# A change to a kernel

A Trainium2 kernel in raw Bass. Each change is traced through the code before it is run; then its result is given, and at the end why.

## The inputs

From the reference program:

~~~python
kernel_name = 'mk_gnn_preln_d2_gnn_r32_8db48f'
~~~

The reference program's inputs, by name, type and shape:

~~~text
x: float32 [625, 512]
src: int32 [10000]
dst: int32 [10000]
edge_type_3: int32 [10000]
node_type_3: int32 [625]
L0_gnn_W_rel: float32 [3, 512, 512]
L0_gnn_b_rel: float32 [3, 512]
L0_gnn_W_self: float32 [3, 512, 512]
L0_gnn_b_self: float32 [3, 512]
L1_gnn_W_qkv: float32 [1536, 512]
L1_gnn_b_qkv: float32 [1536]
L1_gnn_W_ff: float32 [512, 512]
L1_gnn_b_ff: float32 [512]
~~~

## The kernel

This version passes the check below. Parts that the changes do not touch are left out, as marked.

~~~python
from contextlib import ExitStack
import concourse.bass as bass
from concourse import mybir
F32 = mybir.dt.float32
F32R = mybir.dt.float32r
F16 = mybir.dt.float16
F8 = mybir.dt.float8e4
I32 = mybir.dt.int32
ALU = mybir.AluOpType
ACT = mybir.ActivationFunctionType
AX = mybir.AxisListType
P = 128
BIG = 1.0e30
EPS = 1e-5
EXACT16 = 2048
def gnn_kernel(nc, x_d, src_d, dst_d, etype_d, ntype_d, wrel_d, brel_d, wself_d, bself_d,
               wqkv_d, bqkv_d, wff_d, bff_d, out_d):
    N, D = x_d.shape
    E = src_d.shape[0]
    R = wrel_d.shape[0]
    T = wself_d.shape[0]
    DK = 64
    H = D // DK
    KD = D // P
    NT = -(-N // P)
    NP = NT * P
    LAST = N - (NT - 1) * P
    EL = 125
    EC = E // EL
    WIN = 32
    NW = NP // WIN
    G = 6
    HALF = NP // 2
    NWT = R + T
    SCALE = float(DK) ** -0.5
    NS, NPR = 3, 6
    assert (N, D, E, R, T) == (625, 512, 10000, 3, 3) and EC * EL == E
    with ExitStack() as ctx:
        def sb(name, shape, dt):
            return ctx.enter_context(nc.sbuf_tensor(name, shape, dt))
        def sem(name):
            return ctx.enter_context(nc.semaphore(name))
        xs = sb("xs", [P, NT, D], F32)
        ident = sb("ident", [P, P], F32)
        ident16 = sb("ident16", [P, P], F16)
        b0 = sb("b0", [R + T, D], F32)
        bv_rows = sb("bv_rows", [P, D], F32)
        bff_rows = sb("bff_rows", [P, D], F32)
        ybuf = sb("ybuf", [P, 2, D], F32)
        edges_i = sb("edges_i", [EC, 3, EL], I32)
        edge_keys = sb("edge_keys", [P, 2, 96], F32)
        ntype_i = sb("ntype_i", [NT, P], I32)
        ntype_f = sb("ntype_f", [NT, P], F32)
        type_mask = sb("type_mask", [P, NT, T], F32)
        mask6 = sb("mask6", [P, NT, R + T], F16)
        sel6 = sb("sel6", [P, R, R + T], F16)
        cnt6 = sb("cnt6", [R + T, NP], F32)
        bqkv_r = sb("bqkv_r", [3 * KD, P], F32)
        bqk = sb("bqk", [P, 2 * KD], F32)
        chunk_mm = sb("chunk_mm", [EC, 2], F32)
        win_iota = sb("win_iota", [NW, 2], F32)
        c_iota = sb("c_iota", [NW, 2, EC], F32)
        cover = sb("cover", [NW, 3, EC], F32)
        win_c = sb("win_c", [NW, 4], F32)
        bounds = sb("bounds", [1, 3, 32], I32)
        bounds_f = sb("bounds_f", [1, 4, 32], F32)
        stats = sb("stats", [P, NT, 6], F32)
        mv = sb("mv", [P, 2, NT, 2], F32)
        rstd = sb("rstd", [P, 2, NT, 2], F32)
        warm = sb("warm", [P, 2], F32)
        shift = sb("shift", [P, 2, NT], F32)
        eps_c = sb("eps_c", [P, 1], F32)
        mask_add = sb("mask_add", [P, NT, NP], F32)
        neg_max = sb("neg_max", [P, NT, H], F32)
        denom = sb("denom", [P, NT, H], F32)
        recip = sb("recip", [P, 2, H], F32)
        norm = sb("norm", [P, 2, H], F32)
        Z_BYTES = 2 * KD * NP * 4
        W_BYTES = 2 * KD * D * 4
        RAW_BYTES = KD * D * 4
        ctx.enter_context(nc.sbuf_tensor("arena", [P, 167936 // 4], F32))
        arena0 = nc.sbuf_base - 167936
        def place(name, offset, shape, dt):
            return nc.alloc_sbuf_tensor_at(name, shape, dt, offset=arena0 + offset)
# ... lines 85 to 95 left out
        adjT = place("adjT", o_r4 + 10240, [P, NT, R, NP], F16)
        adjT_res = place("adjT_res", o_r4 + 29440, [P, NT, R, NP], F8)
# ... lines 98 to 106 left out
        wffT = place("wffT", o_r4 + 49152, [P, 2, KD, D], F32R)
        q_st = place("q_st", o_z0, [P, H, NP], F32R)
        k_hi = place("k_hi", o_z0 + 20480, [P, H, NP], F32R)
        k_lo = place("k_lo", o_z0 + 40960, [P, H, NP], F32R)
        v_sb = place("v_sb", o_z0 + 61440, [P, NT, D], F32)
        qk_f = place("qk_f", o_ss, [P, 2, NP], F32)
        s_sb = place("s_sb", o_r4, [P, NS, NP], F32)
        p_sb = place("p_sb", o_r4 + 7680, [P, NPR, NP], F32)
        pT = place("pT", o_z1, [P, NT * H, P], F32)
        msg_f = place("msg_f", o_r4 + 23040, [P, KD, P], F32)
        r_sb = place("r_sb", o_r4 + 25088, [P, KD, P], F32)
        msgT = place("msgT", o_r4 + 27136, [P, 2, 2, KD, P], F32R)
        banks = ctx.enter_context(nc.psum_tensor("banks", [P, 8, 512], F32))
        s_fill = sem("s_fill")
        s_edges = sem("s_edges")
        s_nodes = sem("s_nodes")
        s_x = sem("s_x")
        s_bias = sem("s_bias")
        s_raw = [sem("s_raw0"), sem("s_raw1")]
        s_keys = sem("s_keys")
        s_prep = sem("s_prep")
        s_chain = sem("s_chain")
        s_src = [sem("s_src0"), sem("s_src1")]
        s_dst = [sem("s_dst0"), sem("s_dst1")]
        s_slot = [sem("s_slot0"), sem("s_slot1")]
        s_win = sem("s_win")
        s_adj = sem("s_adj")
        s_res = sem("s_res")
# ... lines 135 to 140 left out
        s_whi = sem("s_whi")
        s_wlo = sem("s_wlo")
        s_unit = sem("s_unit")
        s_uhi = sem("s_uhi")
        s_ufree = sem("s_ufree")
# ... lines 146 to 175 left out
        for it in range(2, NT):
# ... lines 177 to 182 left out
        def z_units(r):
            return [("z", r, dt, half) for dt in range(KD) for half in range(2)]
        schedule = [u for u in [("cnt", 1, 0)] + z_units(0) + z_units(1) if u not in first_half]
        for it in range(NT):
# ... lines 187 to 189 left out
        for it in range(NT):
            schedule += [("gemm", 1, it)] + wt_units[3 * it:3 * it + 3]
        schedule += [("wt", 3, 0), ("wt", 3, 1)]
        for it in range(NT):
# ... lines 194 to 204 left out
        def bank(u):
            return banks[:, 5 + number[u] % 3, :]
        def used_weights(eng, q):
            if q < T:
                eng.wait_ge(s_unit, number[("self", q, NT - 1)] + 1)
            else:
                eng.wait_ge(s_gemm, q - T + 1)
# ... lines 212 to 214 left out
        def m_cols(part):
            return (0, 4 * P) if part == 0 else (4 * P, P)
        TURN, PV, RB, FF, FF_STEP = 3.2, 2.8, 10.8, 2.2, 0.3
# ... lines 218 to 221 left out
        for f, at in enumerate(turn_at):
# ... lines 223 to 225 left out
        for it in range(NT):
            msg_at = max(pv_at[(it + 1) * KD - 1], it * H + RB) + 0.1
            placed += [((it + 1) * H, "norm", it), (it * H + RB, "rb", it)]
            placed += [(msg_at, "msg", it * KD + a) for a in range(KD)]
            placed += [(msg_at + FF + FF_STEP * kt, "ff", it * KD + kt) for kt in range(KD)]
            placed.append((msg_at + FF + FF_STEP * (KD - 1) + 0.1, "out", it))
        attention = [(kind, n) for _, kind, n in sorted(placed, key=lambda step: step[0])]
        KCOPY = [(a, hh) for a in range(KD) for hh in range(2)]
        KCOPY_DVE = [(a, 1) for a in range(KD - 2, KD)]
        KCOPY_POOL = [c for c in KCOPY if c not in KCOPY_DVE]
        def split_count(n):
            return 4 * min(n, KD) + 2 * max(n - KD, 0)
        WINDOW_CHUNKS, BOUNDS, EDGE_KEYS, MASKS, BIASES = 6, 9, 10, 14, 16
        block = ctx.enter_context(nc.Block())
        @block.sync
        def _(sp):
            for k, arr in ((1, dst_d), (2, etype_d), (0, src_d)):
                sp.dma_start(edges_i[:, k, :], arr.rearrange("(c p) -> c p", p=EL)).then_inc(s_edges, 16)
            sp.wait_ge(s_fill, 2)
            sp.dma_start(xs[:, 0:NT - 1, :], x_d[0:(NT - 1) * P, :].rearrange("(t p) d -> p t d", p=P)
                         ).then_inc(s_x, 16)
            sp.dma_start(xs[0:LAST, NT - 1, :], x_d[(NT - 1) * P:N, :]).then_inc(s_x, 16)
            for q in range(NWT + 4):
                if q >= 2 and q - 2 < NWT:
                    sp.wait_ge(s_wlo, KD * (q - 1))
                elif q >= 2:
                    sp.wait_ge(s_unit, number[("wt", q - 2 - NWT, KD - 1)] + 1)
                if q < T:
                    w = wself_d[q].rearrange("(k p) n -> p k n", p=P)
                elif q < NWT:
                    w = wrel_d[q - T].rearrange("(k p) n -> p k n", p=P)
                elif q < NWT + 3:
                    w = wqkv_d[(q - NWT) * D:(q - NWT + 1) * D, :].rearrange("(k p) n -> p k n", p=P)
                else:
                    w = wff_d.rearrange("(k p) n -> p k n", p=P)
                sp.dma_start(raw[q % 2][:], w).then_inc(s_raw[q % 2], 16)
            for it in range(NT):
                rows = P if it < NT - 1 else LAST
                sp.wait_ge(s_fin, it + 1)
                sp.dma_start(out_d[it * P:it * P + rows, :], ybuf[0:rows, it % 2, :]).then_inc(s_out[it % 2], 16)
            sp.wait_ge(s_out[0], 16 * -(-NT // 2))
            sp.wait_ge(s_out[1], 16 * (NT // 2))
        @block.gpsimd
        def _(pool):
            nc.gpsimd.memset(ntype_i[:], 0).then_inc(s_fill, 1)
            nc.gpsimd.memset(xs[:, NT - 1, :], 0.0).then_inc(s_fill, 1)
            nc.gpsimd.memset(ident[:], 0.0).then_inc(s_fill, 1)
            pool.wait_ge(s_fill, 3)
            nc.gpsimd.affine_select(out=ident[:], in_=ident[:], compare_op=ALU.not_equal, fill=1.0, base=0,
                                    pattern=[[-1, P]], channel_multiplier=1).then_inc(s_fill, 1)
            nc.gpsimd.iota(win_iota[:], [[WIN, 2]], base=0, channel_multiplier=WIN,
                           allow_small_or_imprecise_dtypes=True).then_inc(s_fill, 1)
            nc.gpsimd.iota(c_iota[:, 0, :], [[1, EC]], base=1, channel_multiplier=0,
                           allow_small_or_imprecise_dtypes=True).then_inc(s_fill, 1)
            nc.gpsimd.iota(c_iota[:, 1, :], [[-1, EC]], base=EC, channel_multiplier=0,
                           allow_small_or_imprecise_dtypes=True).then_inc(s_fill, 1)
            nc.gpsimd.memset(edge_keys[:], -1.0).then_inc(s_fill, 1)
            nc.gpsimd.iota(iota[:], [[1, R * NP]], base=0, channel_multiplier=0,
                           allow_small_or_imprecise_dtypes=True).then_inc(s_fill, 1)
            pool.wait_ge(s_fill, 4)
            nc.gpsimd.tensor_copy(ident16[:], ident[:]).then_inc(s_fill, 1)
            nc.gpsimd.memset(sel6[:], 0.0).then_inc(s_fill, 1)
            nc.gpsimd.memset(mask6[:], 0.0).then_inc(s_fill, 1)
            nc.gpsimd.memset(eps_c[:], EPS).then_inc(s_fill, 1)
            pool.wait_ge(s_fill, 11)
            for r in range(R):
                nc.gpsimd.memset(sel6[:, r, r:r + 1], 1.0).then_inc(s_fill, 1)
            def weights_lo(q, kt):
                pool.wait_ge(s_whi, q + 1)
                nc.gpsimd.tensor_tensor(w_hl[q % 2][:, 1, kt], raw[q % 2][:, kt],
                                        w_hl[q % 2][:, 0, kt].bitcast(F32), ALU.subtract).then_inc(s_wlo, 1)
            pieces = {0: [(0, 0), (0, 1)], 1: [(0, 2), (0, 3)]}
            for q, w0 in ((1, 2), (2, 6), (3, 11)):
                for kt in range(KD):
                    pieces[w0 + kt] = [(q, kt)]
            for w in range(NW):
                for q, kt in pieces.get(w, []):
                    weights_lo(q, kt)
                if 8 <= w < 8 + NT:
                    it = w - 8
                    pool.wait_ge(s_h16hi, it + 1)
                    nc.gpsimd.tensor_tensor(h16[:, 1, it, :], in0[:, it, :], h16[:, 0, it, :], ALU.subtract
                                            ).then_inc(s_h16lo, 1)
            for kt in range(KD):
                weights_lo(4, kt)
            for n, u in enumerate(m_units):
                _, it, part = u
                c0, cn = m_cols(part)
                pool.wait_ge(s_ln, n + 1)
                pool.wait_ge(s_ufree, number[u] + 1)
                nc.gpsimd.tensor_tensor(mask_add[:, it, c0:c0 + cn], mask_add[:, it, c0:c0 + cn],
                                        mlog[:, n % 2, 0:cn], ALU.subtract).then_inc(s_mask, 1)
            for kt in range(KD):
                weights_lo(5, kt)
            for it in range(NT):
                pool.wait_ge(s_bias, 80)
                pool.wait_ge(s_y, it + 1)
                nc.gpsimd.tensor_tensor(xs[:, it, :], xs[:, it, :], bff_rows[:], ALU.add).then_inc(s_xb, 1)
            pool.wait_ge(s_xb, NT)
            for n, (a, hh) in enumerate(KCOPY_POOL):
                pool.wait_ge(s_qk, split_count(a + 1))
                if n:
                    pool.wait_ge(s_kcl, n)
                me, other = 64 * hh, 64 - 64 * hh
                nc.gpsimd.tensor_copy(k_lo[other:other + 64, 2 * a + hh, :],
                                      k_lo[me:me + 64, 2 * a + hh, :].bitcast(F32)).then_inc(s_kcl, 1)
            pool.wait_ge(s_kcl, len(KCOPY_POOL))
            for n in range(NT * KD):
                it, a = divmod(n, KD)
                pool.wait_ge(s_mhi, n + 1)
                nc.gpsimd.tensor_tensor(msgT[:, it % 2, 1, a], msg_f[:, a], msgT[:, it % 2, 0, a].bitcast(F32),
                                        ALU.subtract).then_inc(s_mlo, 1)
        @block.scalar
        def _(act):
            act.wait_ge(s_fill, 1)
            act.dma_start(ntype_i[0:NT - 1, :], ntype_d[0:(NT - 1) * P].rearrange("(t p) -> t p", p=P)
                          ).then_inc(s_nodes, 16)
            act.dma_start(ntype_i[NT - 1:NT, 0:LAST], ntype_d[(NT - 1) * P:N].rearrange("(t p) -> t p", t=1)
                          ).then_inc(s_nodes, 16)
            act.dma_start(b0[0:R, :], brel_d).then_inc(s_bias, 16)
            act.dma_start(b0[R:R + T, :], bself_d).then_inc(s_bias, 16)
            act.dma_start(bqkv_r[:], bqkv_d.rearrange("(o p) -> o p", p=P)).then_inc(s_bias, 16)
            act.dma_start(bv_rows[:], bqkv_d[2 * D:3 * D].partition_broadcast(P)).then_inc(s_bias, 16)
            act.dma_start(bff_rows[:], bff_d.partition_broadcast(P)).then_inc(s_bias, 16)
            def weights_hi(q):
                act.wait_ge(s_raw[q % 2], 16 * (q // 2 + 1))
                if q >= 2:
                    used_weights(act, q - 2)
                nc.scalar.activation(w_hl[q % 2][:, 0], raw[q % 2][:], ACT.Copy).then_inc(s_whi, 1)
            def standard_deviation(layer, t0, t1, count):
                act.wait_ge(s_var, count)
                nc.scalar.activation(rstd[:, layer, t0:t1, 0], mv[:, layer, t0:t1, 1], ACT.Sqrt,
                                     bias=eps_c[:]).then_inc(s_std, 1)
            def store_window(w):
                act.wait_ge(s_win, w + 1)
                nc.scalar.activation(adjT[:, :, :, w * WIN:(w + 1) * WIN],
                                     banks[:, w % 2, 0:NT * R * WIN].rearrange("p (t r i) -> p t r i", t=NT, r=R),
                                     ACT.Copy).then_inc(s_adj, 1)
            act.wait_ge(s_fill, 16)
            nc.scalar.activation(warm[:, 0:1], eps_c[:], ACT.Sqrt)
            weights_hi(0)
            standard_deviation(0, 0, NT, 1)
            act.wait_ge(s_factor, 1)
            def rows0(it):
                nc.scalar.activation(in0[:, it, :], xs[:, it, :], ACT.Relu, bias=shift[:, 0, it:it + 1],
                                     scale=rstd[:, 0, it, 1:2]).then_inc(s_y0, 1)
            def h16_hi(it):
                act.wait_ge(s_y0, it + 1)
                nc.scalar.activation(h16[:, 0, it, :], in0[:, it, :], ACT.Copy).then_inc(s_h16hi, 1)
            for it in range(NT):
                rows0(it)
            def unit_part(u):
                kind = u[0]
                if kind not in ("hT", "z", "wt", "h2T", "q", "k"):
                    return
                act.wait_ge(s_unit, number[u] + 1)
                if kind == "hT":
                    it = u[1]
                    ins = nc.scalar.activation(hT[:, 0, :, it * P:(it + 1) * P],
                                               bank(u).rearrange("p (k i) -> p k i", k=KD), ACT.Copy)
                elif kind == "h2T":
                    it = u[1]
                    ins = nc.scalar.activation(h2T[:, 0, :, it * P:(it + 1) * P],
                                               bank(u).rearrange("p (k i) -> p k i", k=KD), ACT.Relu)
                elif kind == "z":
                    _, r, dt, half = u
                    if u == ("z", 0, 0, 0):
                        act.wait_ge(s_h16lo, NT)
                    ins = nc.scalar.activation(zT[r % 2][:, 0, dt, half * HALF:(half + 1) * HALF],
                                               bank(u)[:, 0:HALF], ACT.Copy)
                elif kind == "wt":
                    _, g, kt = u
                    if u == ("wt", 0, 0):
                        act.wait_ge(s_mask, len(m_units))
                    to = wqkvT[:, 0, kt, g * D:(g + 1) * D] if g < 3 else wffT[:, 0, kt, :]
                    ins = nc.scalar.activation(to, bank(u), ACT.Copy)
                else:
                    _, a, half = u
                    n = a if kind == "k" else KD + a
                    if n == 0:
                        act.wait_ge(s_keys, BIASES)
                    if n >= 2:
                        act.wait_ge(s_qk, split_count(n - 1))
                    ins = nc.scalar.activation(qk_f[:, n % 2, half * HALF:(half + 1) * HALF], bank(u)[:, 0:HALF],
                                               ACT.Identity, bias=bqk[:, n:n + 1],
                                               scale=-SCALE if kind == "q" else 1.0)
                ins.then_inc(s_uhi, 1)
            w_at = {3: 1, 6: 2, 11: 3, 16: 4}
            for w in range(NW):
                if w >= 1:
                    for u in side[w - 1]:
                        unit_part(u)
                store_window(w)
                if w in w_at:
                    weights_hi(w_at[w])
                if 8 <= w < 8 + NT:
                    h16_hi(w - 8)
            for u in side[NW - 1]:
                unit_part(u)
            n_ln = 0
            for u in schedule:
                if u == ("z", 2, 0, 0):
                    weights_hi(5)
# ... lines 429 to 459 left out
                if u[0] == "q" and u[2] == 1:
                    a = u[1]
                    act.wait_ge(s_uhi, act_done[u])
                    for hh in range(2):
                        me = 64 * hh
                        nc.scalar.activation(q_st[me:me + 64, 2 * a + hh, :], qk_f[me:me + 64, (KD + a) % 2, :],
                                             ACT.Copy).then_inc(s_qhi, 1)
            for step in attention:
                kind, n = step
# ... lines 469 to 483 left out
                elif kind == "rb":
                    act.wait_ge(s_rb, n + 1)
                    if n >= 1:
                        act.wait_ge(s_msg, KD * n)
                    nc.scalar.activation(r_sb[:], banks[:, 7, :].rearrange("p (a i) -> p a i", a=KD), ACT.Copy
                                         ).then_inc(s_rsb, 1)
                elif kind == "msg":
                    it, a = divmod(n, KD)
                    act.wait_ge(s_msg, n + 1)
                    if it >= 2:
                        act.wait_ge(s_ff, it - 1)
                    nc.scalar.activation(msgT[:, it % 2, 0, a], msg_f[:, a], ACT.Copy).then_inc(s_mhi, 1)
        @block.vector
        def _(dve):
            links = [0]
            def chain(ins):
                links[0] += 1
                ins.then_inc(s_chain, 1)
                dve.wait_ge(s_chain, links[0])
            dve.wait_ge(s_edges, 48)
            nc.vector.tensor_reduce(chunk_mm[:, 0:1], edges_i[:, 1, :], AX.X, ALU.min).then_inc(s_keys, 1)
            nc.vector.tensor_reduce(chunk_mm[:, 1:2], edges_i[:, 1, :], AX.X, ALU.max).then_inc(s_keys, 1)
            nc.vector.tensor_copy(edges_f[:, 0, :], edges_i[:, 0, :]).then_inc(s_keys, 1)
            nc.vector.scalar_tensor_tensor(out=edges_f[:, 1, :], in0=edges_i[:, 2, :], scalar=float(NP),
                                           in1=edges_i[:, 1, :], op0=ALU.mult, op1=ALU.add).then_inc(s_keys, 1)
            dve.wait_ge(s_nodes, 32)
            nc.vector.tensor_copy(ntype_f[:], ntype_i[:]).then_inc(s_keys, 1)
            def statistics(layer, it):
                chain(nc.vector.bn_stats(stats[:, it, :], xs[:, it, :]))
                return nc.vector.bn_aggr(mv[:, layer, it, :], stats[:, it, :])
            dve.wait_ge(s_fill, 8)
            dve.wait_ge(s_prep, 1)
            low = banks[0:NW, 2, 0:EC]
            high = banks[0:NW, 2, EC:2 * EC]
            chain(nc.vector.tensor_scalar(cover[:, 0, :], low, win_iota[:, 1:2], None, ALU.is_lt))
            chain(nc.vector.scalar_tensor_tensor(out=cover[:, 1, :], in0=high, scalar=win_iota[:, 0:1],
                                                 in1=cover[:, 0, :], op0=ALU.is_ge, op1=ALU.mult))
            chain(nc.vector.tensor_tensor_reduce(cover[:, 2, :], cover[:, 1, :], c_iota[:, 0, :], 1.0, 0.0,
                                                 ALU.mult, ALU.max, win_c[:, 1:2]))
# ... lines 523 to 525 left out
            nc.vector.tensor_scalar(win_c[:, 2:3], win_c[:, 0:1], float(EC - 1), None, ALU.min
                                    ).then_inc(s_keys, 1)
            dve.wait_ge(s_x, 32)
            statistics(0, 0)
# ... lines 530 to 536 left out
            chain(nc.vector.tensor_reduce(bounds_f[:, 3, 31:32], bounds_f[:, 3, 0:NW], AX.X, ALU.max))
            nc.vector.tensor_copy(bounds[:, 0, 0:NW], bounds_f[:, 0, 0:NW]).then_inc(s_keys, 1)
            nc.vector.tensor_copy(bounds[:, 1, 0:NW], bounds_f[:, 2, 0:NW]).then_inc(s_keys, 1)
            nc.vector.tensor_copy(bounds[:, 2, 0:1], bounds_f[:, 3, 31:32]).then_inc(s_keys, 1)
            dve.wait_ge(s_prep, 3)
            nc.vector.tensor_copy(edge_keys[0:EL, :, 0:EC], banks[0:EL, 4, 0:2 * EC].rearrange("p (k c) -> p k c", k=2)
                                  ).then_inc(s_keys, 1)
            for it in range(1, NT):
                ins = nc.vector.bn_stats(stats[:, it, :], xs[:, it, :])
            links[0] += 1
            ins.then_inc(s_chain, 1)
            dve.wait_ge(s_keys, BOUNDS)
            lo = load_bounds(dve, nc, bounds, 0, NW, EC)
            asked = [dve.alloc_register(name=f"asked_dve_{i}") for i in range(2)]
            for par in range(2):
                dve.reg_mov(asked[par], G // 2)
            dve.wait_ge(s_chain, links[0])
            for it in range(1, NT):
                ins = nc.vector.bn_aggr(mv[:, 0, it, :], stats[:, it, :])
            ins.then_inc(s_var, 1)
            def masks():
                for t in range(T):
                    nc.vector.tensor_scalar(type_mask[:, :, t], banks[:, 4, 160:160 + NT], float(t), None,
                                            ALU.is_equal).then_inc(s_keys, 1)
                dve.wait_ge(s_fill, 16)
                dve.wait_ge(s_keys, MASKS - 1)
                nc.vector.tensor_copy(mask6[:, :, R:R + T], type_mask[:]).then_inc(s_keys, 1)
            def biases():
                dve.wait_ge(s_prep, 4)
                nc.vector.tensor_copy(bqk[:, 0:KD], banks[:, 2, 176 + KD:176 + 2 * KD]).then_inc(s_keys, 1)
                nc.vector.tensor_scalar(bqk[:, KD:2 * KD], banks[:, 2, 176:176 + KD], -SCALE, None, ALU.mult
                                        ).then_inc(s_keys, 1)
            def factors(layer, t0, t1):
                chain(nc.vector.reciprocal(rstd[:, layer, t0:t1, 1], rstd[:, layer, t0:t1, 0]))
                nc.vector.scalar_tensor_tensor(out=shift[:, layer, t0:t1], in0=mv[:, layer, t0:t1, 0], scalar=-1.0,
                                               in1=rstd[:, layer, t0:t1, 1], op0=ALU.mult, op1=ALU.mult
                                               ).then_inc(s_factor, 1)
            def hot_group(w, c, ks=range(G)):
                par = w % 2
                for k in ks:
                    if k % (G // 2) == 0:
                        dve.wait_ge(s_slot[par], dve.snap(asked[par], min_val=1, max_val=1 << 20))
                        dve.reg_add(asked[par], asked[par], G // 2)
                        g, n = slice(k, k + G // 2), G // 2
                        nc.vector.tensor_tensor(
                            dst_hot[:, par, g].rearrange("p g (r i) -> p g r i", r=R),
                            iota[:, :, w * WIN:(w + 1) * WIN].unsqueeze(1).broadcast_to([P, n, R, WIN]),
                            edge_keys[:, 1, bass.ds(c + k, n)].unsqueeze(2).unsqueeze(3)
                            .broadcast_to([P, n, R, WIN]), ALU.is_equal).then_inc(s_dst[par], n)
                    nc.vector.tensor_scalar(src_hot[:, par, k, :], iota[:, 0, :],
                                            edge_keys[:, 0, bass.ds(c + k, 1)], None, ALU.is_equal
                                            ).then_inc(s_src[par], 1)
            def further_groups(w):
                with dve.If(hi[w] > lo[w] + G):
                    with dve.Fori(lo[w] + G, hi[w], G) as c:
                        hot_group(w, c)
            def residual(w):
                dve.wait_ge(s_adj, w + 1)
                with dve.If(widest > EXACT16 // EL):
                    nc.vector.tensor_tensor(
                        adjT_res[:, :, :, w * WIN:(w + 1) * WIN],
                        banks[:, w % 2, 0:NT * R * WIN].rearrange("p (t r i) -> p t r i", t=NT, r=R),
                        adjT[:, :, :, w * WIN:(w + 1) * WIN], ALU.subtract, saturate=False)
                nc.vector.engine_nop().then_inc(s_res, 1)
            def unit_part(u):
                kind = u[0]
                b = bank(u)
                dve.wait_ge(s_unit, number[u] + 1)
                if u in act_done:
                    dve.wait_ge(s_uhi, act_done[u])
                if kind in ("hT", "h2T"):
                    it = u[1]
                    to = hT if kind == "hT" else h2T
                    nc.vector.scalar_tensor_tensor(
                        out=to[:, 1, :, it * P:(it + 1) * P], in0=b.rearrange("p (k i) -> p k i", k=KD), scalar=0.0,
                        in1=to[:, 0, :, it * P:(it + 1) * P].bitcast(F32), op0=ALU.max, op1=ALU.subtract
                    ).then_inc(s_ufree, 1)
                elif kind == "self":
                    _, t, it = u
                    m = type_mask[:, it, t:t + 1]
                    if t == 0:
                        nc.vector.tensor_scalar(self_sum[:, it, :], b, m, None, ALU.mult).then_inc(s_ufree, 1)
                    else:
                        dve.wait_ge(s_ufree, number[("self", t - 1, it)] + 1)
                        nc.vector.scalar_tensor_tensor(out=self_sum[:, it, :], in0=b, scalar=m,
                                                       in1=self_sum[:, it, :], op0=ALU.mult, op1=ALU.add
                                                       ).then_inc(s_ufree, 1)
                elif kind == "cnt":
                    half = u[1]
                    nc.vector.tensor_copy(cnt6[:, half * HALF:(half + 1) * HALF], b[0:R + T, 0:HALF]
                                          ).then_inc(s_ufree, 1)
                elif kind == "z":
                    _, r, dt, half = u
                    cols = slice(half * HALF, (half + 1) * HALF)
                    nc.vector.tensor_tensor(zT[r % 2][:, 1, dt, cols], b[:, 0:HALF],
                                            zT[r % 2][:, 0, dt, cols].bitcast(F32), ALU.subtract
                                            ).then_inc(s_ufree, 1)
                elif kind == "wt":
                    _, g, kt = u
                    to = (lambda part: wqkvT[:, part, kt, g * D:(g + 1) * D]) if g < 3 else \
                         (lambda part: wffT[:, part, kt, :])
                    nc.vector.tensor_tensor(to(1), b, to(0).bitcast(F32), ALU.subtract).then_inc(s_ufree, 1)
                elif kind == "m":
                    _, it, part = u
                    n = m_units.index(u)
                    c0, cn = m_cols(part)
                    if n >= 2:
                        dve.wait_ge(s_ln, n - 1)
                    nc.vector.tensor_scalar(mcount[:, n % 2, 0:cn], b[:, 0:cn], 1.0, None, ALU.max
                                            ).then_inc(s_mc, 1)
                    nc.vector.tensor_scalar(mask_add[:, it, c0:c0 + cn], b[:, 0:cn], 0.0, BIG,
                                            ALU.is_equal, ALU.mult).then_inc(s_ufree, 1)
                elif kind == "v":
                    jt = u[1]
                    dve.wait_ge(s_bias, 80)
                    nc.vector.tensor_tensor(v_sb[:, jt, :], b, bv_rows[:], ALU.add).then_inc(s_ufree, 1)
                elif kind == "q":
                    nc.vector.engine_nop().then_inc(s_ufree, 1)
                    if u[2] == 1 and u[1] < KD - 1:
                        split_q(u[1])
                else:
                    nc.vector.engine_nop().then_inc(s_ufree, 1)
                    if u[2] == 1:
                        split_k(u[1])
            def split_q(a):
                f = qk_f[:, (KD + a) % 2, :]
                for hh in range(2):
                    me, other = 64 * hh, 64 - 64 * hh
                    dve.wait_ge(s_qhi, 2 * a + hh + 1)
                    nc.vector.tensor_tensor(q_st[other:other + 64, 2 * a + hh, :], f[me:me + 64],
                                            q_st[me:me + 64, 2 * a + hh, :].bitcast(F32), ALU.subtract
                                            ).then_inc(s_qk, 1)
            def split_k(a):
# ... lines 670 to 673 left out
                for hh in range(2):
# ... lines 675 to 679 left out
                    if (a, hh) in KCOPY_DVE:
                        other = 64 - 64 * hh
                        dve.wait_ge(s_qk, 4 * a + hh + 3)
                        nc.vector.tensor_copy(k_lo[other:other + 64, 2 * a + hh, :],
                                              k_lo[me:me + 64, 2 * a + hh, :].bitcast(F32)).then_inc(s_kcd, 1)
            dve.wait_ge(s_keys, EDGE_KEYS)
            dve.wait_ge(s_fill, 9)
            hot_group(0, lo[0], range(0, G // 2))
            dve.wait_ge(s_std, 1)
            factors(0, 0, NT)
            hot_group(0, lo[0], range(G // 2, G))
            hot_group(1, lo[1])
            hi = load_bounds(dve, nc, bounds, 1, NW, EC)
            widest = dve.value_load(bounds[0:1, 2, 0:1], min_val=1, max_val=EC)
            masks()
            for w in range(NW):
                further_groups(w)
                if 1 < w < NW - 2:
                    hot_group(w + 2, lo[w + 2])
                if w == 2:
                    biases()
                residual(w)
                for u in side[w]:
                    unit_part(u)
                if w <= 1:
                    hot_group(w + 2, lo[w + 2])
            for u in schedule:
                if u[0] == "sum":
                    it = u[1]
                    dve.wait_ge(s_acc, it + 1)
                    chain(nc.vector.tensor_tensor(self_sum[:, it, :], banks[:, it, :], self_sum[:, it, :],
                                                  ALU.add))
                    chain(nc.vector.scalar_tensor_tensor(out=xs[:, it, :], in0=self_sum[:, it, :], scalar=0.0,
                                                         in1=xs[:, it, :], op0=ALU.max, op1=ALU.add))
                    statistics(1, it).then_inc(s_var, 1)
# ... lines 715 to 767 left out
        def _(pe):
            mm = nc.tensor.matmul
            PASSES = ((0, 0), (0, 1), (1, 0))
            pe.wait_ge(s_fill, 4)
            pe.wait_ge(s_keys, 2)
            for k in range(2):
                ins = mm(banks[0:NW, 2, k * EC:(k + 1) * EC], chunk_mm[:, k:k + 1].broadcast_to([EC, NW]),
                         ident[0:EC, 0:EC], start=(k == 0), stop=True, skip_group_check=True)
            ins.then_inc(s_prep, 1)
            pe.wait_ge(s_keys, WINDOW_CHUNKS)
            for k, col in enumerate((2, 1)):
                ins = mm(banks[0:1, 3, k * NW:(k + 1) * NW], win_c[:, col:col + 1], ident[0:NW, 0:NW],
# ... lines 780 to 783 left out
            nc.tensor.transpose(banks[:, 4, 160:160 + NT], ntype_f[:], ident[0:NT, 0:NT]).then_inc(s_prep, 1)
            pe.wait_ge(s_keys, BOUNDS)
            pe.wait_ge(s_fill, 16)
            lo = load_bounds(pe, nc, bounds, 0, NW, EC)
            hi = load_bounds(pe, nc, bounds, 1, NW, EC)
# ... lines 789 to 806 left out
            def window(w):
                if w >= 2:
                    pe.wait_ge(s_res, w - 1)
                turn(w, True)
                with pe.If(hi[w] > lo[w] + G):
                    with pe.Fori(lo[w] + G, hi[w], G):
                        turn(w, False)
                mm(banks[:, w % 2, 500:501], ident16[:], ident16[:, 0:1], start=False, stop=True,
                   skip_group_check=True).then_inc(s_win, 1)
            def adjacency_of(half):
                pe.wait_ge(s_adj, NW // 2 * (half + 1))
                pe.wait_ge(s_res, NW // 2 * (half + 1))
            def take_bank(u):
                if number[u] >= 3:
                    pe.wait_ge(s_ufree, number[u] - 2)
            def unit(u):
                kind = u[0]
# ... lines 824 to 835 left out
                elif kind == "self":
# ... lines 837 to 839 left out
                    if t == 0:
                        pe.wait_ge(s_ufree, number[("hT", it, 0)] + 1)
                    ins = gemm(b, hT, it, w_hl[t % 2], 0, D)
                elif kind == "cnt":
                    half = u[1]
                    cols = slice(half * HALF, (half + 1) * HALF)
                    adjacency_of(half)
                    if half == 0:
                        pe.wait_ge(s_keys, MASKS)
                        pe.wait_ge(s_fill, 16)
                    for it in range(NT):
                        a, z = max(it * P, half * HALF), min((it + 1) * P, (half + 1) * HALF)
                        if a < z:
                            mm(b[0:R + T, a - half * HALF:z - half * HALF], mask6[:, it, :],
                               ident16[:, a - it * P:z - it * P], start=(a == half * HALF), stop=False,
                               skip_group_check=True)
                    with pe.If(widest > EXACT16 // EL):
                        for r in range(R):
                            for jt in range(NT):
                                mm(b[0:R + T, 0:HALF], sel6[:, r, :], adjT_res[:, jt, r, cols], start=False,
                                   stop=False, skip_group_check=True)
                    for r in range(R):
                        for jt in range(NT):
                            ins = mm(b[0:R + T, 0:HALF], sel6[:, r, :], adjT[:, jt, r, cols], start=False,
                                     stop=(r == R - 1 and jt == NT - 1), skip_group_check=True)
                elif kind == "z":
                    _, r, dt, half = u
                    cols = slice(half * HALF, (half + 1) * HALF)
                    adjacency_of(half)
                    if (r, dt, half) == (0, 0, 0):
                        pe.wait_ge(s_h16lo, NT)
                    feats = slice(dt * P, (dt + 1) * P)
                    pairs = [(p, jt) for jt in range(NT) for p in range(2)]
                    def add(adj, pick, start, stop):
                        for n, (p, jt) in enumerate(pick):
                            ins = mm(b[:, 0:HALF], h16[:, p, jt, feats], adj[:, jt, r, cols],
                                     start=(start and n == 0), stop=(stop and n == len(pick) - 1),
                                     skip_group_check=True)
                        return ins
                    add(adjT, pairs[:-1], True, False)
                    with pe.If(widest > EXACT16 // EL):
                        add(adjT_res, pairs, False, False)
# ... lines 882 to 886 left out
                    def add(adj, pick, start, stop):
                        for n, (r, jt) in enumerate(pick):
                            rows = (jt - tiles[0]) * P
                            ins = mm(b[:, rows:rows + P], adj[:, jt, r, it * P:(it + 1) * P], ident16[:],
                                     start=(start and n == 0), stop=(stop and n == len(pick) - 1),
                                     skip_group_check=True)
                        return ins
# ... lines 894 to 904 left out
                elif kind in ("q", "k"):
                    _, a, half = u
                    o = (0 if kind == "q" else D) + a * P
                    if u == ("k", 0, 0):
                        pe.wait_ge(s_ufree, number[("h2T", NT - 1, 0)] + 1)
                    n = 0
                    for kt in range(KD):
# ... lines 912 to 916 left out
                else:
                    pe.wait_ge(s_ufree, number[("h2T", u[1], 0)] + 1)
                    ins = gemm(b, h2T, u[1], wqkvT, 2 * D, D)
                ins.then_inc(s_unit, 1)
            def gemm(to, lhs, it, weights, c0, cn, start=True):
                n = 0
                for kt in range(KD):
                    for pl, pw in PASSES:
                        ins = mm(to, lhs[:, pl, kt, it * P:(it + 1) * P], weights[:, pw, kt, c0:c0 + cn],
                                 start=(start and n == 0), stop=(n == 3 * KD - 1), skip_group_check=True)
                        n += 1
                return ins
            for w in range(NW):
                window(w)
                for u in side[w]:
                    unit(u)
                if w == 1:
                    pe.wait_ge(s_bias, 80)
                    nc.tensor.transpose(banks[:, 2, 176:176 + 3 * KD], bqkv_r[:], ident[0:3 * KD, 0:3 * KD]
                                        ).then_inc(s_prep, 1)
            for u in schedule:
                if u[0] in ("sum", "ln"):
                    continue
                if u[0] != "gemm":
                    unit(u)
                    continue
                _, r, it = u
                if it == 0:
                    pe.wait_ge(s_wlo, KD * (T + r + 1))
                    pe.wait_ge(s_ufree, number[("z", r, KD - 1, 1)] + 1)
                if r == 0:
                    mm(banks[:, it, :], cnt6[:, it * P:(it + 1) * P], b0[:], start=True, stop=False,
                       skip_group_check=True)
                ins = gemm(banks[:, it, :], zT[r % 2], it, w_hl[(T + r) % 2], 0, D, start=False)
                if r == R - 1:
                    ins.then_inc(s_acc, 1)
                elif it == NT - 1:
                    ins.then_inc(s_gemm, 1)
            for step in attention:
                kind, n = step
                if kind == "score":
# ... lines 958 to 973 left out
                elif kind == "turn":
                    pe.wait_ge(s_exp, (4 * n + 3) // NT + 1)
                    if n == 0:
                        pe.wait_ge(s_ufree, len(ring))
                    if n >= 2:
                        pe.wait_ge(s_pta if n % 2 == 0 else s_ptd, n // 2)
# ... lines 980 to 1020 left out
def load_bounds(eng, nc, bounds, row, nw, last):
    _, values = nc.values_load_multi_w_load_instructions(
        bounds[0:1, row, 0:nw], engines=(eng.engine,), min_val=0, max_val=last,
        skip_runtime_bounds_check_because="the vector engine clamped them")
    return values
INPUTS = ["x", "src", "dst", "edge_type_3", "node_type_3", "L0_gnn_W_rel", "L0_gnn_b_rel", "L0_gnn_W_self",
          "L0_gnn_b_self", "L1_gnn_W_qkv", "L1_gnn_b_qkv", "L1_gnn_W_ff", "L1_gnn_b_ff"]
def kernel(**inputs):
# ... lines 1029 to 1033 left out
    for name in INPUTS:
        a = np.ascontiguousarray(inputs[name])
        arrays[f"in_{name}_dram"] = a
        args.append(nc.dram_tensor(f"in_{name}_dram", a.shape, mybir.dt.from_np(a.dtype), kind="ExternalInput").ap())
    shape = inputs["x"].shape
    args.append(nc.dram_tensor("out_0_dram", shape, F32, kind="ExternalOutput").ap())
# ... lines 1040 to 1043 left out
~~~

## The check

Each version is built for the chip and then run in the instruction-level simulator with its race detector on. The run must end, and the outputs must be finite and agree with the reference within bounds. A version can fail by a data race, a semaphore race, a deadlock, NaN or inf, wrong values, a read of memory that it has not written, or a refusal by the build. The simulator fills memory that was never written with NaN and refuses most reads of bytes that still belong to an earlier tile. The race detector takes semaphore waits and drains, with what follows from them, as order. Queue order serves between TensorE's matmuls and transposes, except in the row-tile case below; on another engine it does not order a compute instruction's write after an earlier compute instruction's read, whatever the distance. It also counts as data races, when nothing orders them, two engines on one PSUM bank and 32-partition quadrant, reads included; two matmuls from different row tiles of one tiling mode into one bank and quadrant; and two Pool instructions in which different Q7 cores both read or both write the same 16 partitions, the cores being counted from each operand's start partition. A wait on an engine's compute instruction covers its earlier compute instructions. Most reads of SBUF or PSUM bytes last written under another tensor's name are refused, padding included.

## Change 1, to the kernel above

~~~diff
--- before.py
+++ after.py
@@ -33,6 +33,8 @@
     HALF = NP // 2
     NWT = R + T
     SCALE = float(DK) ** -0.5
+    BG = 32
+    BROWS = 2 * BG + R + T
     NS, NPR = 3, 6
     assert (N, D, E, R, T) == (625, 512, 10000, 3, 3) and EC * EL == E
     with ExitStack() as ctx:
@@ -43,7 +45,7 @@
         xs = sb("xs", [P, NT, D], F32)
         ident = sb("ident", [P, P], F32)
         ident16 = sb("ident16", [P, P], F16)
-        b0 = sb("b0", [R + T, D], F32)
+        bhl = sb("bhl", [BROWS, D], F32R)
         bv_rows = sb("bv_rows", [P, D], F32)
         bff_rows = sb("bff_rows", [P, D], F32)
         ybuf = sb("ybuf", [P, 2, D], F32)
@@ -52,15 +54,15 @@
         ntype_i = sb("ntype_i", [NT, P], I32)
         ntype_f = sb("ntype_f", [NT, P], F32)
         type_mask = sb("type_mask", [P, NT, T], F32)
-        mask6 = sb("mask6", [P, NT, R + T], F16)
-        sel6 = sb("sel6", [P, R, R + T], F16)
-        cnt6 = sb("cnt6", [R + T, NP], F32)
+        mask6 = sb("mask6", [P, NT, BROWS], F16)
+        sel6 = sb("sel6", [P, R, BROWS], F16)
+        cnt6 = sb("cnt6", [BROWS, NP], F32R)
         bqkv_r = sb("bqkv_r", [3 * KD, P], F32)
         bqk = sb("bqk", [P, 2 * KD], F32)
         chunk_mm = sb("chunk_mm", [EC, 2], F32)
         win_iota = sb("win_iota", [NW, 2], F32)
         c_iota = sb("c_iota", [NW, 2, EC], F32)
-        cover = sb("cover", [NW, 3, EC], F32)
+        cover = ybuf[0:NW, 1, 0:3 * EC].rearrange("w (k c) -> w k c", k=3)
         win_c = sb("win_c", [NW, 4], F32)
         bounds = sb("bounds", [1, 3, 32], I32)
         bounds_f = sb("bounds_f", [1, 4, 32], F32)
@@ -122,6 +124,9 @@
         s_nodes = sem("s_nodes")
         s_x = sem("s_x")
         s_bias = sem("s_bias")
+        s_b0 = sem("s_b0")
+        s_bhi = sem("s_bhi")
+        s_blo = sem("s_blo")
         s_raw = [sem("s_raw0"), sem("s_raw1")]
         s_keys = sem("s_keys")
         s_prep = sem("s_prep")
@@ -235,7 +240,9 @@
         KCOPY_POOL = [c for c in KCOPY if c not in KCOPY_DVE]
         def split_count(n):
             return 4 * min(n, KD) + 2 * max(n - KD, 0)
-        WINDOW_CHUNKS, BOUNDS, EDGE_KEYS, MASKS, BIASES = 6, 9, 10, 14, 16
+        WINDOW_CHUNKS, BOUNDS, EDGE_KEYS, MASKS, BIASES = 6, 9, 10, 16, 18
+        BIASES_IN = 9 * 16
+        b_raw = ybuf[0:BROWS, 0, :]
         block = ctx.enter_context(nc.Block())
         @block.sync
         def _(sp):
@@ -289,7 +296,7 @@
             nc.gpsimd.memset(eps_c[:], EPS).then_inc(s_fill, 1)
             pool.wait_ge(s_fill, 11)
             for r in range(R):
-                nc.gpsimd.memset(sel6[:, r, r:r + 1], 1.0).then_inc(s_fill, 1)
+                nc.gpsimd.memset(sel6[:, r, r:BROWS:BG], 1.0).then_inc(s_fill, 1)
             def weights_lo(q, kt):
                 pool.wait_ge(s_whi, q + 1)
                 nc.gpsimd.tensor_tensor(w_hl[q % 2][:, 1, kt], raw[q % 2][:, kt],
@@ -318,7 +325,7 @@
             for kt in range(KD):
                 weights_lo(5, kt)
             for it in range(NT):
-                pool.wait_ge(s_bias, 80)
+                pool.wait_ge(s_bias, BIASES_IN)
                 pool.wait_ge(s_y, it + 1)
                 nc.gpsimd.tensor_tensor(xs[:, it, :], xs[:, it, :], bff_rows[:], ALU.add).then_inc(s_xb, 1)
             pool.wait_ge(s_xb, NT)
@@ -342,11 +349,13 @@
                           ).then_inc(s_nodes, 16)
             act.dma_start(ntype_i[NT - 1:NT, 0:LAST], ntype_d[(NT - 1) * P:N].rearrange("(t p) -> t p", t=1)
                           ).then_inc(s_nodes, 16)
-            act.dma_start(b0[0:R, :], brel_d).then_inc(s_bias, 16)
-            act.dma_start(b0[R:R + T, :], bself_d).then_inc(s_bias, 16)
             act.dma_start(bqkv_r[:], bqkv_d.rearrange("(o p) -> o p", p=P)).then_inc(s_bias, 16)
             act.dma_start(bv_rows[:], bqkv_d[2 * D:3 * D].partition_broadcast(P)).then_inc(s_bias, 16)
             act.dma_start(bff_rows[:], bff_d.partition_broadcast(P)).then_inc(s_bias, 16)
+            act.wait_ge(s_b0, 1)
+            for g in range(3):
+                act.dma_start(b_raw[g * BG:g * BG + R, :], brel_d).then_inc(s_bias, 16)
+                act.dma_start(b_raw[g * BG + R:g * BG + R + T, :], bself_d).then_inc(s_bias, 16)
             def weights_hi(q):
                 act.wait_ge(s_raw[q % 2], 16 * (q // 2 + 1))
                 if q >= 2:
@@ -416,6 +425,9 @@
                     for u in side[w - 1]:
                         unit_part(u)
                 store_window(w)
+                if w == 4:
+                    act.wait_ge(s_bias, BIASES_IN)
+                    nc.scalar.activation(bhl[:], b_raw, ACT.Copy).then_inc(s_bhi, 1)
                 if w in w_at:
                     weights_hi(w_at[w])
                 if 8 <= w < 8 + NT:
@@ -500,6 +512,7 @@
                 links[0] += 1
                 ins.then_inc(s_chain, 1)
                 dve.wait_ge(s_chain, links[0])
+            nc.vector.memset(b_raw, 0.0).then_inc(s_b0, 1)
             dve.wait_ge(s_edges, 48)
             nc.vector.tensor_reduce(chunk_mm[:, 0:1], edges_i[:, 1, :], AX.X, ALU.min).then_inc(s_keys, 1)
             nc.vector.tensor_reduce(chunk_mm[:, 1:2], edges_i[:, 1, :], AX.X, ALU.max).then_inc(s_keys, 1)
@@ -559,8 +572,10 @@
                     nc.vector.tensor_scalar(type_mask[:, :, t], banks[:, 4, 160:160 + NT], float(t), None,
                                             ALU.is_equal).then_inc(s_keys, 1)
                 dve.wait_ge(s_fill, 16)
-                dve.wait_ge(s_keys, MASKS - 1)
-                nc.vector.tensor_copy(mask6[:, :, R:R + T], type_mask[:]).then_inc(s_keys, 1)
+                dve.wait_ge(s_keys, MASKS - 3)
+                for g in range(3):
+                    nc.vector.tensor_copy(mask6[:, :, g * BG + R:g * BG + R + T], type_mask[:]
+                                          ).then_inc(s_keys, 1)
             def biases():
                 dve.wait_ge(s_prep, 4)
                 nc.vector.tensor_copy(bqk[:, 0:KD], banks[:, 2, 176 + KD:176 + 2 * KD]).then_inc(s_keys, 1)
@@ -623,8 +638,11 @@
                                                        ).then_inc(s_ufree, 1)
                 elif kind == "cnt":
                     half = u[1]
-                    nc.vector.tensor_copy(cnt6[:, half * HALF:(half + 1) * HALF], b[0:R + T, 0:HALF]
-                                          ).then_inc(s_ufree, 1)
+                    cols = slice(half * HALF, (half + 1) * HALF)
+                    lo_rows = slice(2 * BG, BROWS)
+                    chain(nc.vector.tensor_copy(cnt6[:, cols], b[0:BROWS, 0:HALF]))
+                    nc.vector.tensor_tensor(cnt6[lo_rows, cols], b[lo_rows, 0:HALF],
+                                            cnt6[lo_rows, cols].bitcast(F32), ALU.subtract).then_inc(s_ufree, 1)
                 elif kind == "z":
                     _, r, dt, half = u
                     cols = slice(half * HALF, (half + 1) * HALF)
@@ -648,7 +666,7 @@
                                             ALU.is_equal, ALU.mult).then_inc(s_ufree, 1)
                 elif kind == "v":
                     jt = u[1]
-                    dve.wait_ge(s_bias, 80)
+                    dve.wait_ge(s_bias, BIASES_IN)
                     nc.vector.tensor_tensor(v_sb[:, jt, :], b, bv_rows[:], ALU.add).then_inc(s_ufree, 1)
                 elif kind == "q":
                     nc.vector.engine_nop().then_inc(s_ufree, 1)
@@ -698,6 +716,10 @@
                     hot_group(w + 2, lo[w + 2])
                 if w == 2:
                     biases()
+                if w == 10:
+                    dve.wait_ge(s_bhi, 1)
+                    nc.vector.tensor_tensor(bhl[BG:BG + R + T, :], b_raw[BG:BG + R + T, :],
+                                            bhl[BG:BG + R + T, :].bitcast(F32), ALU.subtract).then_inc(s_blo, 1)
                 residual(w)
                 for u in side[w]:
                     unit_part(u)
@@ -850,17 +872,17 @@
                     for it in range(NT):
                         a, z = max(it * P, half * HALF), min((it + 1) * P, (half + 1) * HALF)
                         if a < z:
-                            mm(b[0:R + T, a - half * HALF:z - half * HALF], mask6[:, it, :],
+                            mm(b[0:BROWS, a - half * HALF:z - half * HALF], mask6[:, it, :],
                                ident16[:, a - it * P:z - it * P], start=(a == half * HALF), stop=False,
                                skip_group_check=True)
                     with pe.If(widest > EXACT16 // EL):
                         for r in range(R):
                             for jt in range(NT):
-                                mm(b[0:R + T, 0:HALF], sel6[:, r, :], adjT_res[:, jt, r, cols], start=False,
+                                mm(b[0:BROWS, 0:HALF], sel6[:, r, :], adjT_res[:, jt, r, cols], start=False,
                                    stop=False, skip_group_check=True)
                     for r in range(R):
                         for jt in range(NT):
-                            ins = mm(b[0:R + T, 0:HALF], sel6[:, r, :], adjT[:, jt, r, cols], start=False,
+                            ins = mm(b[0:BROWS, 0:HALF], sel6[:, r, :], adjT[:, jt, r, cols], start=False,
                                      stop=(r == R - 1 and jt == NT - 1), skip_group_check=True)
                 elif kind == "z":
                     _, r, dt, half = u
@@ -931,7 +953,7 @@
                 for u in side[w]:
                     unit(u)
                 if w == 1:
-                    pe.wait_ge(s_bias, 80)
+                    pe.wait_ge(s_bias, BIASES_IN)
                     nc.tensor.transpose(banks[:, 2, 176:176 + 3 * KD], bqkv_r[:], ident[0:3 * KD, 0:3 * KD]
                                         ).then_inc(s_prep, 1)
             for u in schedule:
@@ -945,7 +967,9 @@
                     pe.wait_ge(s_wlo, KD * (T + r + 1))
                     pe.wait_ge(s_ufree, number[("z", r, KD - 1, 1)] + 1)
                 if r == 0:
-                    mm(banks[:, it, :], cnt6[:, it * P:(it + 1) * P], b0[:], start=True, stop=False,
+                    if it == 0:
+                        pe.wait_ge(s_blo, 1)
+                    mm(banks[:, it, :], cnt6[:, it * P:(it + 1) * P], bhl[:], start=True, stop=False,
                        skip_group_check=True)
                 ins = gemm(banks[:, it, :], zT[r % 2], it, w_hl[(T + r) % 2], 0, D, start=False)
                 if r == R - 1:
~~~

### Trace

1. Hunks in order.
- `BG = 32`, `BROWS = 70` are new constants.
- `b0` becomes `bhl` [70, 512] F32R. `mask6` and `sel6` widen from 6 to 70 columns. `cnt6` becomes [70, 640] F32R.
- `cover` becomes a view of `ybuf` slot 1, and `b_raw` a view of rows 0:70 of slot 0.
- New semaphores are `s_b0`, `s_bhi`, `s_blo`. `MASKS` is 16, `BIASES` 18, `BIASES_IN` 144.
- Pool writes a strided column set of `sel6`. Its bias wait, the `v` wait and the PE wait at `w == 1` go to 144.
- Scalar issues six bias DMAs into `b_raw` after `s_b0`, and copies `b_raw` to `bhl` at `w == 4`.
- Vector zeroes `b_raw`, makes three `mask6` copies, splits `cnt6` rows 64:70, and forms the low part of `bhl` rows 32:38 at `w == 10`.
- PE count matmuls write 70 partitions. The bias matmul uses `cnt6` and `bhl`, after `s_blo`.

2. Space, in bytes per partition. Main items: `xs` 10240, `ident` and `ident16` 768, three row buffers 6144, `ybuf` 4096, `edges_i` 1500, `edge_keys` 768, ntype pair 1024, `type_mask` 60, `mask6` 700, `sel6` 420, `cnt6` 2560, `bqkv_r` and `bqk` 544, `chunk_mm` and `win_iota` 16, `c_iota` 640, `win_c` 16, bounds pair 896, `stats` through `eps_c` 332, `mask_add` 12800, softmax smalls 448. That is 43972. With the arena, 167936, it makes 211908. Rounding each tensor to 32 adds about 220, giving near 212128. The Trainium skill's SBUF page puts the usable size at about 208 KiB, or 212992. Some 700 bytes remain; `cover`'s 960 went while the two masks grew 1024.

3. Does the fill count shift? `sel6[:, r, r:BROWS:BG]` is columns r, r+32, r+64: three elements, one memset per r. The increments still end at 16, and `pool.wait_ge(s_fill, 11)` still follows the zeroing of `sel6`. Nothing moves.

4. Key counts: before `masks()` the value is `EDGE_KEYS` = 10. Three type masks give 13 = `MASKS - 3`. Three copies give 16, two biases 18. PE waits 16 before the first count unit and Scalar waits 18 for `bqk`. All columns of `mask6` outside the copies are zero from Pool's memset, covered by `s_fill` 16.

5. Bias arrival: three DMAs stand before the `s_b0` wait, six after: 9 × 16 = 144. Every printed waiter waits for the whole total, so no partial mix of DMA completions can satisfy one. Could the wait on `s_b0` stall? Vector's memset is its first instruction and needs nothing. Only the three HWDGE loads precede it on Scalar's list, apart from the node loads, which depend on `s_fill` 1.

6. First contents of `b_raw`: the memset covers all 70 rows; the DMAs then write rows 0:6, 32:38 and 64:70, ordered by `s_b0`. The Scalar copy at `w == 4` waits 144, so every byte it reads is written, the padding rows as zeros. All views carry the name `ybuf`.

7. Does `w == 10` deadlock? Vector waits `s_bhi` 1 while at window 10. Scalar raises it after `store_window(4)`, which needs `s_win` 5. PE window 4 needs `s_res` 3, and Vector has passed residual 9 by then. Scalar's side units before that belong to windows below 4, already served by PE. No edge points back to Vector's window 10.

8. The low-part instruction: inputs `b_raw[32:38]` and `bhl[32:38]`, output `bhl[32:38]`, all starting in one quadrant, so the Vector page's warning about different quadrants does not apply. The read of DMA data is ordered through Scalar's wait on `s_bias` followed by `s_bhi`. The in-place output has the same addresses as `in1`.

9. Reuse of `ybuf` is the sharpest question: queue order does not order a Vector write after an earlier read. The final writes to `ybuf` lie in omitted lines. For slot 0, Vector's read at window 10 raises `s_blo`; PE waits it before the first bias matmul; later PE matmuls raise `s_acc`, and Vector executes `dve.wait_ge(s_acc, it + 1)` in "sum", before any attention output. Scalar's read precedes `s_bhi`, which Vector waited for. For slot 1, the `cover` reads come before the `win_c[:, 2:3]` instruction that increments `s_keys` to 6; PE waits `WINDOW_CHUNKS`, and Vector takes waits on later PE work. Reads are therefore ordered before Vector's attention output reuses either slot.

10. Count unit: for half 0, columns 0:320, the pieces are it 0, 1 and 2 (128, 128, 64 columns). The first has start set, clearing the bank on quadrants 0 to 2 as the PSUM page describes for M = 70; later pieces find clear bits and overwrite. `sel6` matmuls then add over the same 70 rows. Half 1 runs likewise with pieces 64, 128, 128. Padding columns of both masks are zero, so padding rows of the result are zero.

11. Vector's evacuation: `chain(...)` copies 70 rows and waits on `s_chain`. Then rows 64:70 become b minus the rounded copy. Only one tensor input is in PSUM, both start at partition 64. `s_ufree` rises once, after the second read, so PE's `take_bank` still protects the bank. The unit is outside any `If`, so `links` matches execution.

12. Arithmetic: group 0 gives count-high × bias-high, group 1 count-high × bias-low, group 2 count-low × bias-high. This mirrors `PASSES`. Column order holds: `sel6` selects relations in 0:3, `mask6` types in 3:6, matching the rows of `brel_d` and `bself_d`.

13. Bias matmul: K = 70, M = 128, N = 512 in one bank, both operands F32R and written as F32R. `s_blo` covers both `bhl` writers. For `cnt6`, PE waits `s_ufree` of `("z", 0, 3, 1)`; `("cnt", 1, 0)` heads the schedule before half-1 work, and half 0 was served in a side list. `unit` and `first_half` are partly unseen, but `adjacency_of(1)` needs `s_adj` 20, so a half-1 z unit cannot come early.

14. Weighing: no counter, extent or ordering fault appears. The riskiest new access is `b_raw` sharing `ybuf` with the output; `s_blo`, then `s_acc`, closes it. The remaining doubts are the narrow space margin and omitted lines. The forecast is a pass.

Verdict before the run: it passes the check (chance of passing: 88 in 100).

### Result

The version passed the check.

## Why change 1 passed

A near version failed with a data race:

~~~text
RaceCondition: Serialization hazard (Pool instruction with Q7 core 2 reading SBUF partitions 32-47 then Pool instruction with Q7 core 0 reading SBUF partitions 32-47): the earlier instruction is Pool instruction #28 and engine Pool is only synchronized with Pool instructions through #25 when the current instruction issues; two Q7 cores both reading, or both writing, the same 16 SBUF partitions at the same time can corrupt data and hang the Pool engine (seen on trn2 hardware). Make the Pool engine wait for the earlier instruction's completion before it issues the current one.
Earlier instruction:
[cut]
~~~

From that version to this one:

~~~diff
--- before.py
+++ after.py
@@ -309,8 +309,4 @@
                 for q, kt in pieces.get(w, []):
                     weights_lo(q, kt)
-                if w == 4:
-                    pool.wait_ge(s_bhi, 1)
-                    nc.gpsimd.tensor_tensor(bhl[BG:BG + R + T, :], b_raw[BG:BG + R + T, :],
-                                            bhl[BG:BG + R + T, :].bitcast(F32), ALU.subtract).then_inc(s_blo, 1)
                 if 8 <= w < 8 + NT:
                     it = w - 8
@@ -721,4 +717,8 @@
                 if w == 2:
                     biases()
+                if w == 10:
+                    dve.wait_ge(s_bhi, 1)
+                    nc.vector.tensor_tensor(bhl[BG:BG + R + T, :], b_raw[BG:BG + R + T, :],
+                                            bhl[BG:BG + R + T, :].bitcast(F32), ALU.subtract).then_inc(s_blo, 1)
                 residual(w)
                 for u in side[w]:
~~~

The most fragile place is the subtract that makes the low part of the bias, on rows `bhl[BG:BG + R + T, :]`, partitions 32 to 37.

In the near version Pool ran it at `w == 4`, between `weights_lo` instructions that start at partition 0. The message states the rule: two Q7 cores both reading the same 16 partitions, with no wait between. It counts cores from the operand's start, so a start at 32 puts core 0 on partitions 32-47, where a full-height instruction uses core 2. Pool had waited only through #25 when the later instruction issued, and the earlier was #28. The later instruction is this subtract, the only one on Pool's list that starts at partition 32, and the earlier is likely a `weights_lo` subtract: `pool.wait_ge(s_bhi, 1)` waits for Scalar, not for Pool's own work.

In this version the same subtract stands on Vector at `w == 10`, after `dve.wait_ge(s_bhi, 1)`, so that Pool pair no longer exists. Both inputs and the output start at partition 32, which also keeps clear of the Vector page's different-quadrant hang. `s_blo` then gates the first bias matmul through `pe.wait_ge(s_blo, 1)`. Pool's one changed compute instruction, the strided `sel6` memset, still starts at partition 0.

The trace in hindsight. Step 8 decided the placement on Vector: it checked the one-quadrant start and the order through `s_bhi`. It did not test the Pool core rule, which this version has no new instruction to meet. Step 9 closed `b_raw`'s sharing of `ybuf` with the attention output by `s_blo` and then `s_acc`.

Step 5 is true but brief in "Only the three HWDGE loads precede it on Scalar's list, apart from the node loads, which depend on `s_fill` 1": Scalar itself waits `s_fill` 1 before the node loads, so the bias loads stand behind that wait too. It is met by Pool's first memset, so the conclusion stands.

Step 9 rested on left-out output lines, and step 13 on the left-out `first_half`. The pass settles the space doubt of step 2 for the build, and the ordering doubts for the checker; it settles nothing about the chip.

To carry over. When a small instruction on rows that start at partition 32 is added, check which engine runs it: on Pool the Q7 cores are counted from that start, so it needs a wait or an explicit drain behind earlier Pool work in which a different Q7 core reads the same 16 partitions that it reads, or writes the same 16 that it writes.
